# A change to a kernel

A Trainium2 kernel in raw Bass. Each change is traced through the code before it is run; then its result is given, and at the end why.

## The inputs

From the reference program:

~~~python
kernel_name = 'mk_decoder_preln_d1_seqx_r4_9ad3fe'
~~~

The reference program's inputs, by name, type and shape:

~~~text
x: float32 [16, 128, 256]
ctx_1024: float32 [16, 128, 256]
L0_attn_latent_w: float32 [256, 72]
L0_attn_latent_b: float32 [72]
L0_attn_Wd_w: float32 [16, 256, 72]
L0_attn_Wd_b: float32 [16, 72]
L0_attn_out_w: float32 [1152, 256]
L0_attn_out_b: float32 [256]
L0_xattn_w: float32 [1, 1, 256]
L0_xattn_u: float32 [1, 1, 256]
L0_ffn_router_w: float32 [8, 256]
L0_ffn_w_gate: float32 [8, 512, 256]
L0_ffn_w_up: float32 [8, 512, 256]
L0_ffn_w_down: float32 [8, 256, 512]
~~~

## The kernel

This version passes the check below. Parts that the changes do not touch are left out, as marked.

~~~python
import numpy as np
import concourse.bass as bass
from concourse import mybir
from contextlib import ExitStack
B, T, C = 16, 128, 256
H, L = 16, 72
NE, F = 8, 512
GB = 4
NG = B // GB
NU = NG * 16
EPS = 1e-5
TN = B * T
TW = 256
CAP = TN + TW
HW = 128
NT = (2 * TN + NE * (TW - 1)) // TW
NBIG = 2 * TN // TW
NREST = NT - NBIG
PHASES = [-(-(2 * (TN * 3 // 4) - NE * (TW - 1)) // TW), NT]
NX = 4
NQ = L // 8
NB = 2
NK = B // NB
PAIRED = 5
UNITS = ([(k, NB * k + i, hq) for k in range(PAIRED) for hq in range(4) for i in range(NB)]
         + [(k, NB * k + i, hq) for k in range(PAIRED, NK) for i in range(NB) for hq in range(4)])
PER = 4 * NB
PARTS_Q = ((0, 2), (2, 4), (4, 6), (6, 8), (8, 9))
PARTS_O = ((0, 3), (3, 5), (5, 7), (7, 9))
def packing(n):
    return (n // NB, NB) if n < PER * PAIRED else (4 * PAIRED + n - PER * PAIRED, 1)
def packed_upto(b):
    return 1 + max(packing(n)[0] for n, u in enumerate(UNITS) if u[1] == b)
ZTWO = 4 * PAIRED
def z_home(n):
    z, nb = packing(n)
    if nb == NB:
        return z % 2, None, z // 2
    return (z - ZTWO) % 4 // 2, (z - ZTWO) % 2, (z - ZTWO) // 4
def last_of(g):
    return 4 * GB * (g + 1)
def phase(j):
    return sum(j >= z for z in PHASES)
def parts_of(j):
    return 2 if j < NBIG else 1
def parts_before(j):
    return sum(parts_of(i) for i in range(max(j, 0)))
def unit(j, n=0):
    return 2 * j + n if j < NBIG else 2 * NBIG + j - NBIG
def gathered(j):
    return sum(parts_of(i) for i in range(j % NX, j + 1, NX))
STEPS = """
bn.1.0.0.0 ctx.0 bn.1.0.0.2 agg.1.0.0.4 rs.1.0.0.4 nmb.1.0.0.4 xn.1.0.0.0 split xn.1.0.0.2 tx.1.0.0.4.0 tx.1.0.0.4.1 consts kt.0 bn.1.1.0.0
    bn.1.1.0.2 q.0.0 q.0.1 q.0.2 q.0.3 q.0.4 va.0 vb.0 w1.0.0 agg.1.1.0.4
S.0
S.1 rs.1.1.0.4 nmb.1.1.0.4 w2.0.0 N.0 xn.1.1.0.0 N.1 xn.1.1.0.2 w3.0.0 w6.0.0
S.2 T.0 w4.0.0 w5.0.0 tx.1.1.0.4.0 w1.0.1 N.2 q.1.0
S.3 w7.0.0 ctx.1 q.1.1 Y.0 tx.1.1.0.4.1 T.1
S.4 q.1.2 w8.0.0.0 w2.0.1 q.1.3 Y.1 N.3 T.2 w3.0.1 w4.0.1
S.5 q.1.4 w5.0.1 N.4 Y.2 N.5 T.3
S.6 w8.0.0.1 w8.0.0.2 Y.3 w8.0.0.3 xb.2 xb.3 xb.0 T.4 w1.1.0
S.7 T.5 wa.0.0 Y.4
S.8 N.6 N.7 q.2.0 wb.0.0
S.9 T.6 bn.1.2.0.0 w6.0.1 Y.5 w7.0.1 w8.0.1.0 q.2.1 bn.1.2.0.2
S.10 kt.1 T.7 Y.6 q.2.2 N.8 w2.1.0 w3.1.0 Y.7 T.8 N.9 agg.1.2.0.4 rs.1.2.0.4
S.11 va.1 bn.1.3.0.0 ctx.2 vb.1 bn.1.3.0.2
S.12 Y.8 N.10 N.11 w4.1.0 w5.1.0 T.9 agg.1.3.0.4 xb.1 rs.1.3.0.4 w8.0.1.1 w8.0.1.2 w1.1.1 q.2.3 Y.9 N.12 T.10
S.13 w8.0.1.3 wa.0.1
S.14 O.0.0 T.11 Y.10 q.2.4 N.13 wb.0.1 w6.1.0
S.15 O.0.1 T.12 Y.11 w7.1.0 w8.1.0.0 N.14 N.15 Y.12 w2.1.1 O.0.2 T.13
S.16 nmb.1.2.0.4 w3.1.1 w4.1.1 q.3.0 w5.1.1 Y.13 O.0.3 T.14
S.17 w8.1.0.1 q.3.1 N.16 Y.14 O.1.0 O.1.1 w8.1.0.2 w8.1.0.3 w1.2.0 wa.1.0 T.15
S.18 N.17
S.19 T.16 q.3.2 N.18 Y.15 O.1.2 Y.16 xn.1.2.0.0 xn.1.2.0.2 wb.1.0 w6.1.1 w7.1.1 add.0 T.17 w8.1.1.0 O.1.3 tx.1.2.0.4.0 q.3.3 N.19 w2.2.0 T.18
S.20 Y.17
S.21 w3.2.0 w4.2.0 N.20 ctx.3 N.21 tx.1.2.0.4.1 T.19
S.22 w5.2.0 Y.18 w1.2.1 w8.1.1.1 O.2.0 kt.2 q.3.4 N.22 T.20 Y.19 w8.1.1.2 w8.1.1.3
S.23 va.2 vb.2 O.2.1 T.21 Y.20 wa.1.1
S.24 q.4.0 wb.1.1 Y.21 T.22 O.2.2 xb.4 w6.2.0 N.23
S.25 w7.2.0 w8.2.0.0
S.26 q.4.1 xb.5 N.24 Y.22 w2.2.1 T.23 O.2.3 w3.2.1 O.3.0 O.3.1 O.3.2 O.3.3 w4.2.1 w5.2.1 N.25 N.26 add.1 T.24
S.27 Y.23 bn.2.0.0.0 bn.2.0.0.2 agg.2.0.0.4 rs.2.0.0.4 q.4.2 N.27 Y.24 w1.3.0 T.25 q.4.3 nr.0.0.4 sig.0.0.0 w8.2.0.1
S.28 Y.25 w8.2.0.2 x2.0.0.0.0 T.26 sig.0.0.2 w8.2.0.3 wa.2.0 q.4.4
S.29 O.4.0 N.28 Y.26 T.27 x2.0.0.2.0 N.29 out.0.0.4
S.30 O.4.1 bn.3.0.0.0 bn.3.0.0.2 agg.3.0.0.4 wb.2.0 w6.2.1 Y.27 rs.3.0.0.4 T.28
S.31 O.4.2 O.4.3 T.29 nmb.3.0.0.4 xn.3.0.0.0 w7.2.1 w8.2.1.0 xn.3.0.0.2 xd.0.0.4 Y.28
S.32 N.30 w2.3.0 q.5.0 Y.29 N.31 N.32 tx.3.0.0.4.0 w3.3.0 T.30
S.33 O.5.0 w4.3.0 w5.3.0 w1.3.1 q.5.1 Y.30 O.5.1 w8.2.1.1 tx.3.0.0.4.1 w8.2.1.2 T.31
S.34 w8.2.1.3 lg.0.0.4.0 lg.0.0.4.2 Y.31 T.32 lgc.0.0.4 N.33 N.34
S.35 q.5.2 r1.0.0.4 r2.0.0.4 ra.0.0.4 O.5.2 add.2 nmb.1.3.0.4 O.5.3 N.35 T.33 Y.32 xn.1.3.0.0 xn.1.3.0.2 wa.2.1
S.36 r3.0.0.4 rw.0.0.4 r4.0.0.4.0.0 Y.33 N.36 T.34
S.37 q.5.3 Y.34 tx.1.3.0.4.0 T.35 wb.2.1 w6.3.0 w7.3.0
S.38 w8.3.0.0 q.5.4 N.37 N.38 O.6.0 tx.1.3.0.4.1 r4.0.0.4.0.2 Y.35 T.36 O.6.1 O.6.2 w2.3.1 w3.3.1 w8.3.0.1
S.39 r4.0.0.4.1.0 w8.3.0.2 q.6.0 Y.36 T.37
S.40 w4.3.1 O.6.3 r4.0.0.4.1.2 N.39 xb.6 N.40 xb.7 kt.3 O.7.0 Y.37 T.38
S.41 bn.2.1.0.0
S.42 T.39 q.6.1 Y.38
S.43 Y.39 O.7.1 T.40 w5.3.1 N.41 w8.3.0.3 wa.3.0 N.42 O.7.2 O.7.3 q.6.2 add.3 bn.2.1.0.2 agg.2.1.0.4 rs.2.1.0.4 va.3 Y.40 vb.3 N.43 T.41
S.44 nr.1.0.4 T.42 sig.1.0.0 x2.1.0.0.0 sig.1.0.2 x2.1.0.2.0 q.6.3 Y.41 out.1.0.4 wb.3.0 w6.3.1
S.45 N.44 T.43 O.8.0 O.8.1 bn.3.1.0.0 bn.3.1.0.2
S.46 N.45 Y.42 q.6.4 agg.3.1.0.4 O.8.2 O.8.3 rs.3.1.0.4 Y.43 T.44 nmb.3.1.0.4 xn.3.1.0.0 xn.3.1.0.2
S.47 w7.3.1 N.46 w8.3.1.0 O.9.0 O.9.1 O.9.2 Y.44
S.48 add.4 xd.1.0.4 O.9.3 N.47 T.45 tx.3.1.0.4.0 O.10.0 O.10.1 N.48 T.46 w8.3.1.1 w8.3.1.2 w8.3.1.3 q.7.0 Y.45 tx.3.1.0.4.1
S.49 q.7.1 O.10.2 Y.46 lg.1.0.4.0 T.47 lg.1.0.4.2 lgc.1.0.4 O.10.3 wa.3.1 N.49 r1.1.0.4 Y.47 wb.3.1
S.50 r2.1.0.4 T.48 q.7.2
S.51 ra.1.0.4 r3.1.0.4 rw.1.0.4 r4.1.0.4.0.0 T.49
S.52 Y.48 N.50 q.7.3 Y.49 N.51 r4.1.0.4.0.2 O.11.0 O.11.1 N.52 add.5 O.11.2 O.11.3 T.50 r4.1.0.4.1.0 bn.2.2.0.0
S.53 T.51 Y.50
S.54 bn.2.2.0.2 agg.2.2.0.4 q.7.4 T.52 Y.51
S.55 rs.2.2.0.4 nr.2.0.4 N.53 N.54 Y.52 sig.2.0.0 x2.2.0.0.0 sig.2.0.2 x2.2.0.2.0 T.53
S.56 N.55 O.12.0 O.12.1 bn.3.2.0.0 bn.3.2.0.2 agg.3.2.0.4 T.54
S.57 Y.53 O.12.2 rs.3.2.0.4 nmb.3.2.0.4 O.12.3 xn.3.2.0.0 Y.54 xn.3.2.0.2 N.56 T.55 xd.2.0.4 tx.3.2.0.4.0 Y.55 T.56 tx.3.2.0.4.1
S.58 N.57
S.59 lg.2.0.4.0 out.2.0.4 N.58 lg.2.0.4.2 T.57 lgc.2.0.4 r4.1.0.4.1.2 r1.2.0.4 r2.2.0.4
S.60 O.13.0 O.13.1 N.59 ra.2.0.4 r3.2.0.4 N.60 Y.56 rw.2.0.4 O.13.2 r4.2.0.4.0.0 T.58
S.61 p1.0 owh T.59 p2.0 O.13.3 r4.2.0.4.0.2 Y.57
S.62 r4.2.0.4.1.0 Y.58 N.61 r4.2.0.4.1.2 p3.0
S.63 Y.59 add.6 bn.2.3.0.0 ltk.3 agg.2.3.0.2 rs.2.3.0.2 N.62 N.63 T.60 gtk.0 Y.60 nr.3.0.2 sig.3.0.0 x2.3.0.0.1 gtk.1 O.14.0
# ... lines 119 to 230 left out
def schedule():
    order = steps_of(STEPS)
    def emit(*step):
        if step[1] < NT:
            order.append(step)
    def split_w(j, k):
        if j < NBIG:
# ... lines 238 to 240 left out
            elif j + 3 < NT:
# ... lines 242 to 267 left out
    for j in range(NBIG, NT):
# ... lines 269 to 278 left out
    result(NT - 1)
# ... lines 280 to 282 left out
        self.eng, self.met = eng, {}
    def wait_ge(self, sem, value):
        if value > self.met.get(id(sem), 0):
            self.met[id(sem)] = value
            self.eng.wait_ge(sem, value)
def build(nc, x, ctxin, lw, lb, wd, wdb, ow, owh, ob, xw, xu, rw, wf, out, xs, xd):
# ... lines 289 to 299 left out
    def xt_count(*s):
        return sum(z[0] == "tx" and z[1] == s[1] and place[z] <= place[s] for z in place)
    def nth(*s):
        return place[s]
    def before(name, at):
        return sum(s[0] == name for s in ORDER[:at])
    ctx = ExitStack()
    with ctx:
        def sb(name, shape, dt=fp32, stack=ctx):
            return stack.enter_context(nc.sbuf_tensor(name, shape, dt))
        def sem(name):
            return ctx.enter_context(nc.semaphore(name))
# ... lines 312 to 324 left out
        PI = sb("PI", [1, 2 * NT], i32)
        TKS = sb("TKS", [128, NG, 2, GB, 2])
        TK = sb("TK", [128, NT, 2, 2])
# ... lines 328 to 394 left out
        RUN = piece(NE)
        ecap = piece(NE)
        jio = piece(NT)
        big = piece(NT * NE).rearrange("p (j e) -> p j e", e=NE)
        big2 = piece(NT * NE).rearrange("p (j e) -> p j e", e=NE)
        pl = piece(16 * NE).rearrange("p (n e) -> p n e", e=NE)
        pj = piece(8 * NT).rearrange("p (n j) -> p n j", j=NT)
        nhalf = piece(4)
        N2 = 2 * NE
        NB2 = NBIG - PHASES[0]
        bigr = [piece(NT * N2).rearrange("p (j e) -> p j e", e=N2) for _ in range(2)]
        pr = piece(7 * N2).rearrange("p (n e) -> p n e", e=N2)
        rem, twos = piece(NE), piece(NE)
        scal = piece(2)
        pos, half = piece(NT), piece(NT)
        q4 = piece(4 * (NREST + 1)).rearrange("p (n i) -> p n i", i=NREST + 1)
        assert off[0] <= 2640
        rWd = arena[:, 0:2304].rearrange("p (k m r) -> p k m r", k=2, m=NQ)
        rLw = arena[:, 2304:2304 + 2 * L].rearrange("p (k l) -> p k l", k=2)
        mf = EX[:, 0:2, :].rearrange("p a (b s) -> p (a b) s", s=128)
        ut_f = EX[:, 2, 0:128]
        pad = EX[:, 3, 0:144].rearrange("p (a c) -> p a c", c=2)
        xv = x.rearrange("b t c -> t b c")
        ov = out.rearrange("b t c -> t b c")
        outr = out.rearrange("b t c -> (b t) c")
        ep, ev, FA, FB, FC, FD = (arena[:, 518 * i:518 * i + 517] for i in range(6))
        cu, cw = [cxa[:, 1024:1536], cu2[:, 0:512]], [cxa[:, 1536:2048], cu2[:, 512:1024]]
        epv = ep[:, 0:516].rearrange("p (b j) -> p b j", j=129)[:, :, 1:129]
        evv = ev[:, 0:516].rearrange("p (b j) -> p b j", j=129)[:, :, 1:129]
        cuv, cwv = ([a[:, 0:512].rearrange("p (b j) -> p b j", j=128) for a in z] for z in (cu, cw))
        TR2 = PO[:, 1, :]
        trv = TR2.rearrange("p (b j) -> p b j", j=128)
        def fwd(a):
            return a[:, 0:516].rearrange("p (b j) -> p b j", j=129)[:, :, 0:128]
        def bwd(a):
            return a[:, 1:517].rearrange("p (b j) -> p b j", j=129)[:, :, 1:129]
        s_x = [sem(f"x_loaded{g}") for g in range(NG)]
        s_small, s_lw, s_wd, s_ow, s_ctx = sem("small_loaded"), sem("lw_loaded"), sem("wd_loaded"), sem("ow_loaded"), sem("ctx_loaded")
        s_fill = sem("padding_filled")
        s_cpool, s_cact, s_cdve = sem("pool_constants"), sem("act_constants"), sem("dve_constants")
        s_nhalf, s_zero, s_d0, s_padset, s_rowset = sem("power_set"), sem("arena_zeroed"), sem("d0_filled"), sem("padding_set"), sem("zero_row_set")
        s_vown, s_gown = sem("dve_own"), sem("pool_own")
        s_bn, s_ve, s_rstd, s_nmb, s_xn = sem("bn_done"), sem("var_ready"), sem("rstd_ready"), sem("shift_ready"), sem("xn_ready")
        s_tx, s_txhi, s_txlo, s_xt3 = sem("xn_transposed"), sem("xt_hi"), sem("xt_lo"), sem("xt3_ready")
        s_kt, s_kth = sem("keys"), sem("keys_ready")
        s_va, s_v = sem("values"), sem("values_ready")
        s_q, s_qp = sem("queries"), sem("queries_biased")
        s_qd = [sem(f"queries_by_head{i}") for i in range(2)]
        s_S, s_max, s_exp, s_rcp, s_prob = sem("scores"), sem("row_max"), sem("exps"), sem("row_rcp"), sem("probs")
        s_T, s_pt = sem("probs_transposed"), sem("pt_ready")
        s_Y, s_z = sem("mixed"), sem("zt_ready")
        s_zd = [sem(f"z_packed{i}") for i in range(2)]
        s_zh = [[sem(f"z_packed_half{i}{j}") for j in range(2)] for i in range(2)]
        s_owh = sem("ow_by_head_loaded")
        s_O, s_xb, s_add = sem("projected"), sem("x_biased"), sem("x1_added")
        s_wexp, s_evv, s_wcu, s_wcw = sem("ek"), sem("ekv"), sem("cur_k"), sem("cur_kv")
        s_scan, s_wsum, s_wrcp, s_wb, s_wk = sem("scans"), sem("wkv_sums"), sem("wkv_rcp"), sem("wkv_transposed"), sem("wkv_ready")
        s_nr, s_sig, s_ex, s_x2p, s_x2d = sem("half_rstd"), sem("gate"), sem("gated"), sem("x2_by_pool"), sem("x2_by_dve")
        s_lg, s_lgc, s_r2, s_rexp, s_rank, s_run, s_slot, s_wgt = (sem(n) for n in (
            "logits", "logits_copied", "choices", "gate_exps", "ranks", "run_counts", "slots", "weights"))
        s_pe_, s_pr = sem("plan_experts"), sem("plan_rows")
        s_xd = [sem(f"xd_stored{i}") for i in range(5)]
        s_sc = [sem(f"slots_scattered{i}") for i in range(NG)]
        s_out = [sem(f"x2_stored{i}") for i in range(5)]
        s_gtk, s_gw = [sem(f"first_tokens_loaded{i}") for i in range(3)], [sem(f"first_w_loaded{k}") for k in range(3)]
        s_tk = [sem(f"tokens_loaded{i}") for i in range(4)]
        s_wf = [[sem(f"w_loaded{i}_{k}") for k in range(3)] for i in range(2)]
        s_xg = [sem(f"rows_gathered{i}") for i in range(NX)]
        s_whi, s_wlo = [sem(f"w_hi{k}") for k in range(3)], [sem(f"w_lo{k}") for k in range(3)]
        s_tg, s_gthi, s_gtlo = sem("rows_transposed"), sem("gt_hi"), sem("gt_lo")
        s_up, s_silu, s_h, s_hrhi, s_hrlo = sem("gate_up"), sem("silu"), sem("hidden"), sem("hr_hi"), sem("hr_lo")
        s_dn, s_y, s_acc = sem("down"), sem("y_ready"), sem("y_added")
        s_ws = [[sem(f"rest_w_loaded{i}_{k}") for k in range(3)] for i in range(NREST)]
        s_gts = sem("rest_rows_copied")
        POOLC = {n: i + 1 for i, n in enumerate(("ident", "mask", "iota", "ut", "ones"))}
        IDX = len(POOLC) + NG + 4
        ACTC = {n: i + 1 for i, n in enumerate(("lw", "identr", "mask", "ut", "onem", "wd", "ew", "eu"))}
        DVEC = {n: i + 1 for i, n in enumerate(("lw", "wd", "wdb", "ios", "ecap", "jio", "halves", "run"))}
        N_SMALL = 6 * 16
        def xt_bank(kind, g, k):
            return PTB if (kind, g, k) == (1, 0, 1) else TR
        tr_free, last = {}, None
        tr2_free, last2 = {}, None
        xn_free, last_xn = {}, None
        sig_before = {}
        x2_count = {"p": 0, "d": 0}
        x2_at = {}
        for at, s in enumerate(ORDER):
            name, a = s[0], s[1:]
            if name == "wb":
                tr2_free[s] = last2
            if name in ("tx", "kt", "r3") or name == "va" or (name == "lg" and a[3] == 0):
                tr_free[s] = last
            if name == "tx" and xt_bank(a[0], a[1], a[4]) is TR:
                last = (s_txlo if a[0] == 1 else s_xt3, xt_count(*s))
            elif name == "kt":
                last = (s_kth, nth(*s))
            elif name == "vb":
                last = (s_v, nth(*s))
            elif name == "wb":
                last2 = (s_wk, nth(*s))
            elif name == "lgc":
                last = (s_lgc, nth(*s))
            elif name == "r3":
                last = (s_run, nth(*s))
            elif name == "x2":
                who = "d" if a[3] else "p"
                x2_count[who] += 1
                x2_at[a[0], a[2]] = (s_x2d if a[3] else s_x2p, x2_count[who])
            elif name == "nmb":
                xn_free[a[0], a[1], a[2]] = last_xn
                last_xn = a
            elif name == "nr":
                sig_before[s] = before("sig", at)
        def tk_loaded(j):
            return (s_gtk[j], 16) if j < 3 else (s_tk[j % 4], 16 * (j // 4 + (j % 4 == 3)))
        def q_tiles(k, i):
            return NQ * k + PARTS_Q[i][1]
        def q_loaded(k):
            return 16 * NQ * (k // 2 + 1)
        def q_upto(g):
            return max(nth(*s) for s in ORDER if s[0] == "q" and s[1] // 2 == g)
        def sync_program(e):
            sp = Waits(e)
            x_load = lambda g: e.dma_start(X[:, GB * g:GB * g + GB, :], xv[:, GB * g:GB * g + GB, :]).then_inc(s_x[g], 16)
            x_load(0)
            e.dma_start(rLw, lw).then_inc(s_lw, 16)
            e.dma_start(rWd, wd).then_inc(s_wd, 16)
            sp.wait_ge(s_wd, 16)
            x_load(1)
            def load_ctx(g):
                if g:
                    sp.wait_ge(s_evv, nth("w1", g - 1, 1))
                e.dma_start(CX, ctxin[:, :, GB * g:GB * (g + 1), :]).then_inc(s_ctx, 16)
                if g == 0:
                    e.dma_start(Ow[:, :, :], ow).then_inc(s_ow, 16)
                    sp.wait_ge(s_padset, 2)
                    for k in range(2):
                        e.dma_start(xs.rearrange("(a p r) c -> a p (r c)", a=2, p=128)[k], EX[:, 3, 0:144]).then_inc(s_fill, 16)
                    sp.wait_ge(s_rowset, 1)
                    e.dma_start(xd[TN:TN + 1, :], WK[0][0:1, 0, :]).then_inc(s_fill, 16)
                    x_load(2)
                    x_load(3)
            def queries_by_head(k, i):
                sp.wait_ge(s_qp, q_tiles(k, i))
                if k > 1:
                    sp.wait_ge(s_S, PER * (k - 1))
                for m in range(*PARTS_Q[i]):
                    e.dma_start(qT[k % 2][m:m + L - NQ + 1:NQ, :, :], qP[:, m, :]).then_inc(s_qd[k % 2], 16)
            def pack_z(n):
                k, b, hq = UNITS[n]
                z, nb = packing(n)
                if b < B - 1 and (nb == 1 or b % NB == NB - 1):
                    sp.wait_ge(s_z, n + 1)
                    sp.wait_ge(s_O, 4 * NB * (k - 1))
# ... lines 550 to 555 left out
            def load_ow_by_head():
                sp.wait_ge(s_S, PER * (NK - 1))
                e.dma_start(qT[0][:, 4:16, :], owh[:, 0:12, :]).then_inc(s_owh, 16)
                e.dma_start(qT[0][:, 0:4, :], owh[:, 12:16, :]).then_inc(s_owh, 16)
            def store_x2(g, b0, nb):
                for b in range(b0, b0 + nb, 2):
                    sp.wait_ge(*x2_at[g, b])
                lo, hi = GB * g + b0, GB * g + b0 + nb
                e.dma_start(ov[:, lo:hi, :], X[:, lo:hi, :]).then_inc(s_out[g + b0 // 2], 16)
            def store_xn(g, b0, nb):
                sp.wait_ge(s_xn, 2 * nth("xn", 3, g, b0, nb - 2))
                r0 = T * (GB * g + b0)
                e.dma_start(xd[r0:r0 + T * nb, :].rearrange("(b t) c -> t b c", t=T), XN[:, b0:b0 + nb, :]).then_inc(s_xd[g + b0 // 2], 16)
            def load_rest_w(j, k):
                r, (a, b) = j - NBIG, PARTS[k]
                sp.wait_ge(s_pe_, phase(j) + 1)
                if r == 0:
                    sp.wait_ge(s_z, NU)
                    sp.wait_ge(s_O, 4 * B)
                elif r < 3:
                    sp.wait_ge(s_whi[k], NBIG - 2 + r)
                    sp.wait_ge(s_wlo[k], NBIG - 2 + r)
                else:
                    sp.wait_ge(s_dn, NBIG - 1 if r < 5 else NBIG)
                v = e.value_load(PI[0:1, j:j + 1], min_val=0, max_val=NE - 1)
                e.dma_start(WL[r][:, a:b], wf[bass.ds(v, 1), :, a:b].rearrange("a p n -> (a p) n")).then_inc(s_ws[r][k], 16)
            def load_w(j, k):
                i, (a, b) = j % 2, PARTS[k]
                sp.wait_ge(s_pe_, phase(j) + 1)
                if i:
                    sp.wait_ge(s_S, NU)
                    sp.wait_ge(s_O, 4 * B - 1)
                else:
                    sp.wait_ge(s_wb, total["wb"])
                    sp.wait_ge(s_scan, 4 * total["w5"])
                    sp.wait_ge(s_wsum, 5 * total["wa"])
                if j > 1:
                    sp.wait_ge(s_whi[k], j - 1)
                    sp.wait_ge(s_wlo[k], j - 1)
                v = e.value_load(PI[0:1, j:j + 1], min_val=0, max_val=NE - 1)
                e.dma_start(WR[i][:, a:b], wf[bass.ds(v, 1), :, a:b].rearrange("a p n -> (a p) n")).then_inc(s_wf[i][k], 16)
            def load_tk(j):
                sp.wait_ge(s_pr, phase(j) + 1)
                for i in range(3 + phase(j)):
                    sp.wait_ge(s_sc[i], SCATTERS)
                sp.wait_ge(s_fill, 48)
                if j > 6:
                    sp.wait_ge(*tk_loaded(j - 4))
                v = e.value_load(PI[0:1, NT + j:NT + j + 1], min_val=0, max_val=NE * CAP - TW)
                if j < NBIG:
                    e.dma_start(TK[:, j, :, :], xs[bass.ds(v, TW), :].rearrange("(p a) c -> p a c", a=2)).then_inc(s_tk[j % 4], 16)
                else:
                    e.dma_start(TK[:, j, 0, :], xs[bass.ds(v, HW), :]).then_inc(s_tk[j % 4], 16)
            for name, *a in steps_of(SYNC_STEPS):
                if name == "ctx":
                    load_ctx(*a)
                elif name == "q":
                    queries_by_head(*a)
                elif name == "Y":
                    pack_z(*a)
                elif name == "owh":
                    load_ow_by_head()
                elif name == "out":
                    store_x2(*a)
                elif name == "xd":
                    store_xn(*a)
                elif name == "lw" and a[0] >= NBIG:
                    load_rest_w(*a)
                elif name == "lw":
                    load_w(*a)
                elif name == "ltk":
                    load_tk(*a)
            sp.wait_ge(s_acc, 16 * parts_before(NT))
            for i in range(NG):
                sp.wait_ge(s_sc[i], SCATTERS)
            for i in range(5):
                sp.wait_ge(s_out[i], 16)
                sp.wait_ge(s_xd[i], 16)
        def tensor_program(e):
            pe = Waits(e)
            def mm3(o, lt, rt_, start, stop, skip=False):
                for n, (a, b) in enumerate(((0, 0), (0, 1), (1, 0))):
                    r = e.matmul(o, lt(a), rt_(b), start=start and n == 0, stop=stop and n == 2, skip_group_check=skip)
                return r
            def tr_wait(*s):
                if tr_free[s]:
                    pe.wait_ge(*tr_free[s])
            def tr2_wait(*s):
                if tr2_free[s]:
                    pe.wait_ge(*tr2_free[s])
            def transpose_xn(kind, g, b0, nb, k):
                pe.wait_ge(s_xn, 2 * nth("xn", kind, g, b0, nb - 2))
                pe.wait_ge(s_cpool, POOLC["ident"])
                bank = xt_bank(kind, g, k)
                if bank is TR:
                    tr_wait("tx", kind, g, b0, nb, k)
                for b in range(b0, b0 + nb):
                    p = e.transpose(bank[:, 128 * b:128 * b + 128], XN[:, b, 128 * k:128 * k + 128], ident[:, :])
                p.then_inc(s_tx, 1)
            def keys(g):
                xnT = xnTs[g % 2]
                pe.wait_ge(s_txlo, xt_count("tx", 1, g, 0, GB, 1))
                pe.wait_ge(s_cact, ACTC["lw"])
                pe.wait_ge(s_cdve, DVEC["lw"])
                tr_wait("kt", g)
                for k in range(2):
                    p = mm3(TR[0:L, :], lambda a: Lw[:, a, k, :], lambda a: xnT[:, a, k, :], k == 0, k == 1)
                p.then_inc(s_kt, 1)
            def values(g):
                pe.wait_ge(s_kth, nth("kt", g))
                tr_wait("va", g)
                for b in range(GB):
                    p = e.transpose(TR[:, L * b:L * b + L], KT[g % 2][:, 128 * b:128 * b + 128], ident[0:L, 0:L])
                p.then_inc(s_va, 1)
            def queries(k, i):
                g = k // 2
                xnT = xnTs[g % 2]
                pe.wait_ge(s_cact, ACTC["wd"])
                pe.wait_ge(s_cdve, DVEC["wd"])
                pe.wait_ge(s_txlo, xt_count("tx", 1, g, 0, GB, 1))
                if i or k:
                    pe.wait_ge(s_qp, q_tiles(k, i - 1) if i else q_tiles(k - 1, len(PARTS_Q) - 1))
                c = 256 * (k % 2)
                for m in range(*PARTS_Q[i]):
                    o = 256 * (m - PARTS_Q[i][0])
                    for k_ in range(2):
                        p = mm3(QB[:, o:o + 256], lambda a: Wd[:, a, k_, m, :], lambda a: xnT[:, a, k_, c:c + 256], k_ == 0, k_ == 1)
                p.then_inc(s_q, 1)
            def scores(n):
                k, b, hq = UNITS[n]
                g, S = b // GB, SB[n % 2]
                c, r = 128 * (b % NB), 128 * (b % GB)
                pe.wait_ge(s_cact, ACTC["mask"])
                pe.wait_ge(s_exp, 4 * (n - 1))
                e.matmul(S[:, :], identr[:, :], maskr[:, :, :].rearrange("p a b -> p (a b)"), start=True, stop=False, skip_group_check=True)
                pe.wait_ge(s_qd[k % 2], q_loaded(k))
                pe.wait_ge(s_kth, nth("kt", g))
                for j in range(4):
                    p = e.matmul(S[:, 128 * j:128 * j + 128], qT[k % 2][:, 4 * hq + j, c:c + 128], KT[g % 2][:, r:r + 128],
                                 start=False, stop=True, skip_group_check=True)
                p.then_inc(s_S, 1)
            def transpose_probs(n):
                pe.wait_ge(s_prob, n + 1)
# ... lines 699 to 759 left out
            def transpose_rows(j):
# ... lines 761 to 767 left out
                m = parts_of(j)
# ... lines 769 to 804 left out
            def rest_down(j):
# ... lines 806 to 808 left out
                pe.wait_ge(s_y, parts_before(j - 1))
                for fc in range(4):
                    p = e.matmul(PO[:, j % 2, 0:C], HS[j % 2][:, fc, :], dn[:, fc, :], start=fc == 0, stop=fc == 3)
                p.then_inc(s_dn, 1)
            def down(j):
# ... lines 814 to 817 left out
                pe.wait_ge(s_y, 2 * (j - 1))
# ... lines 819 to 823 left out
                p.then_inc(s_dn, 1)
            for name, *a in steps_of(TENSOR_STEPS):
# ... lines 826 to 857 left out
                elif name == "dn":
                    down(*a)
        def scalar_program(e):
# ... lines 861 to 932 left out
                ac.wait_ge(s_wcu, n - 1)
                e.activation(epv, CX[:, k], ACT.Exp).then_inc(s_wexp, 1)
            def ctx_cur(g, k):
                n = nth("w2", g, k)
                ac.wait_ge(s_wexp, n)
                ac.wait_ge(s_wb, n - 2)
                ac.wait_ge(s_cact, ACTC["eu"])
                e.activation(cuv[k], epv, ACT.Copy, scale=xus[:, k:k + 1]).then_inc(s_wcu, 1)
            def ctx_cur_v(g, k):
                n = nth("w4", g, k)
                ac.wait_ge(s_evv, n)
                ac.wait_ge(s_wb, n - 2)
                e.activation(cwv[k], evv, ACT.Copy, scale=xus[:, k:k + 1]).then_inc(s_wcw, 1)
            def wkv_out(g, k):
                ac.wait_ge(s_wb, nth("wb", g, k))
                ac.wait_ge(s_fill, 48)
                if g >= 2:
                    ac.wait_ge(s_ex, nth(*[s for s in ORDER if s[0] == "x2" and s[1] == g - 2][-1]))
                e.activation(WK[g % 2][:, :, 128 * k:128 * k + 128], trv, ACT.Copy, scale=0.5).then_inc(s_wk, 1)
            def gate(g, b0, b):
                nb = 4 if g < NG - 1 else 2
                ac.wait_ge(s_nr, 2 * nth("nr", g, b0, nb))
                ac.wait_ge(s_fill, 48)
                ac.wait_ge(s_cact, ACTC["ut"])
                if (g - 1, b) in x2_at:
                    ac.wait_ge(*x2_at[g - 1, b])
                for b_ in (b, b + 1):
                    e.activation(EX[:, b_, :], X[:, GB * g + b_, :], ACT.Tanh, bias=mr[:, b_ - b0:b_ - b0 + 1], scale=nr[:, b_ - b0:b_ - b0 + 1]).then_inc(s_sig, 1)
            def gate_exps(g, b0, nb):
                n = nth("r2", g, b0, nb)
                E2 = rt[:, 8:10, 0:nb, :]
                ac.wait_ge(s_r2, n)
                e.activation(E2, E2, ACT.Exp).then_inc(s_rexp, 1)
            def w_hi(j, k):
                i, (a, b) = j % 2, PARTS[k]
                if j == 0:
                    ac.wait_ge(s_gw[k], 16)
                else:
                    ac.wait_ge(s_wf[i][k], 16 * (j // 2 + i))
                if j == 0:
                    ac.wait_ge(s_q, total["q"])
                elif j == 1:
                    ac.wait_ge(s_Y, NU)
                elif k == 2:
                    ac.wait_ge(s_dn, j - 1)
                else:
                    ac.wait_ge(s_up, 4 * (j - 1))
                e.activation(WF[i][:, 0, a:b], WR[i][:, a:b], ACT.Copy).then_inc(s_whi[k], 1)
            def rows_hi(j):
                ac.wait_ge(s_tg, j + 1)
                ac.wait_ge(s_up, 2 * unit(j - 1))
                if j >= NBIG:
                    e.activation(GS[j % 2][:, :, :], TG[:, 0:C].rearrange("p (k t) -> p k t", k=2), ACT.Copy).then_inc(s_gts, 1)
                    return
                e.activation(GT[j % 2][:, 0, :, :], TG[:, :].rearrange("p (k t) -> p k t", k=2), ACT.Copy).then_inc(s_gthi, 1)
            def silu(j, n):
                u = unit(j, n)
                ac.wait_ge(s_up, 2 * u + 1)
                ac.wait_ge(s_h, u - 1)
                e.activation(SG[u % 2][:, :], GP[u % 2][:, :], ACT.Silu).then_inc(s_silu, 1)
            def hidden_hi(j, n):
                ac.wait_ge(s_h, 2 * j + n + 1)
                ac.wait_ge(s_dn, j - 1)
                if j < 2:
                    ac.wait_ge(s_O, 4 * B)
                e.activation(HR[j % 2][:, 0, 2 * n:2 * n + 2, :], HF[n][:, :].rearrange("p (f t) -> p f t", f=2), ACT.Copy).then_inc(s_hrhi, 1)
            def weigh(j):
                ac.wait_ge(s_dn, j + 1)
                ac.wait_ge(*tk_loaded(j))
                if j > 1:
                    ac.wait_ge(s_acc, 16 * parts_before(j - 1))
                for a_ in range(parts_of(j)):
                    e.activation(Y[j % 2][:, a_, :], PO[:, j % 2, C * a_:C * a_ + C], ACT.Copy, scale=TK[:, j, a_, 1:2]).then_inc(s_y, 1)
            for name, *a in steps_of(SCALAR_STEPS):
                if name == "consts":
                    constants()
                elif name == "xn":
                    normalise(*a)
                elif name == "tx":
                    xt_hi(*a)
                elif name == "kt":
                    copy_keys(*a)
                elif name == "q":
                    copy_queries(*a)
                elif name == "S":
                    exps(*a)
                elif name == "T":
                    copy_probs(*a)
                elif name == "w1":
                    ctx_exp(*a)
                elif name == "w2":
                    ctx_cur(*a)
                elif name == "w4":
                    ctx_cur_v(*a)
                elif name == "wb":
                    wkv_out(*a)
                elif name == "sig":
                    gate(*a)
                elif name == "r2":
                    gate_exps(*a)
                elif name == "sw":
                    w_hi(*a)
                elif name == "tg":
                    rows_hi(*a)
                elif name == "si":
                    silu(*a)
                elif name == "sh":
                    hidden_hi(*a)
                elif name == "dn":
                    weigh(*a)
        def vector_program(e):
            ve_ = Waits(e)
            own = [0]
            def mark(i):
                own[0] += 1
                i.then_inc(s_vown, 1)
                return own[0]
            def done(i):
                ve_.wait_ge(s_vown, mark(i))
            def sub_lo(o, src, hi):
                return e.tensor_tensor(o, src, hi.bitcast(fp32), ALU.subtract)
            def split_weights():
                ve_.wait_ge(s_cact, ACTC["lw"])
                sub_lo(Lw[:, 1], rLw, Lw[:, 0]).then_inc(s_cdve, 1)
                ve_.wait_ge(s_cact, ACTC["wd"])
                flat = lambda a: a.rearrange("p k m r -> p (k m r)")
                e.scalar_tensor_tensor(out=flat(Wd[:, 1]), in0=flat(rWd), scalar=0.25, in1=flat(Wd[:, 0].bitcast(fp32)),
                                       op0=ALU.mult, op1=ALU.subtract).then_inc(s_cdve, 1)
            def constants():
                ve_.wait_ge(s_small, N_SMALL)
                e.tensor_scalar(wdb_s, wdb_s, 0.25, None, ALU.mult).then_inc(s_cdve, 1)
                ve_.wait_ge(s_cpool, POOLC["iota"])
                e.tensor_copy(ios, io.bitcast(i32)).then_inc(s_cdve, 1)
                ve_.wait_ge(s_cpool, IDX)
                e.tensor_copy(ecap, pl[:, 0, :].bitcast(i32)).then_inc(s_cdve, 1)
                e.tensor_copy(jio, pj[:, 0, :].bitcast(i32)).then_inc(s_cdve, 1)
                e.tensor_copy(q4[:, 2:4, :], q4[:, 0:2, :].bitcast(i32)).then_inc(s_cdve, 1)
                e.tensor_copy(RUN, pl[:, 0, :].bitcast(i32)).then_inc(s_cdve, 1)
            def bn(kind, g, b0, q):
                if kind == 1:
                    ve_.wait_ge(s_x[g], 16)
# ... lines 1074 to 1249 left out
            def plan_rows():
# ... lines 1251 to 1259 left out
                e.tensor_copy(PI[0:1, NT:NT + n], rs).then_inc(s_pr, 1)
            pairs_odds, tops, bases, ones = (pr[0:1, n, :] for n in range(4))
            by_kind = lambda a: a.rearrange("p (c e) -> p c e", c=2)
            n2 = NT - PHASES[0]
# ... lines 1264 to 1279 left out
            def last_tiles():
# ... lines 1281 to 1300 left out
                e.tensor_copy(PI[0:1, PHASES[0]:NT], rows).then_inc(s_pe_, 1)
            def last_rows():
# ... lines 1303 to 1317 left out
                e.tensor_copy(PI[0:1, NT + PHASES[0]:2 * NT], rows).then_inc(s_pr, 1)
# ... lines 1319 to 1330 left out
            def rest_hidden(j):
# ... lines 1332 to 1334 left out
                ve_.wait_ge(s_dn, j - 1)
# ... lines 1336 to 1414 left out
        def gpsimd_program(e):
# ... lines 1416 to 1436 left out
            e.iota(pj[:, 0, :].bitcast(i32), pattern=[[1, NT]], base=0, channel_multiplier=0).then_inc(s_cpool, 1)
# ... lines 1438 to 1441 left out
            e.memset(pad[:, :, 0:1].bitcast(i32), TN).then_inc(s_padset, 1)
# ... lines 1443 to 1463 left out
            def add_bias(i):
                xb = X[:, 2 * i:2 * i + 2, :]
                po.wait_ge(s_xn, 2 * nth("xn", 1, i // 2, 0, 2))
                po.wait_ge(s_small, N_SMALL)
                e.tensor_tensor(xb, xb, obb.unsqueeze(1).broadcast_to([128, 2, C]), ALU.add).then_inc(s_xb, 1)
            def add_den(g, k, n):
                c = cuv[k]
                po.wait_ge(s_scan, 4 * (n - 1) + 2)
                po.wait_ge(s_wcu, n)
                e.tensor_tensor(c, c, fwd(FA), ALU.add).then_inc(s_wsum, 1)
                po.wait_ge(s_wsum, 5 * (n - 1) + 1)
                e.tensor_tensor(c, c, bwd(FB), ALU.add).then_inc(s_wsum, 1)
            def add_num(g, k, n):
                c = cwv[k]
                po.wait_ge(s_scan, 4 * n)
                po.wait_ge(s_wcw, n)
                e.tensor_tensor(c, c, fwd(FC), ALU.add).then_inc(s_wsum, 1)
                po.wait_ge(s_wsum, 5 * (n - 1) + 3)
                e.tensor_tensor(c, c, bwd(FD), ALU.add).then_inc(s_wsum, 1)
            def wkv(g, k, n):
                po.wait_ge(s_wrcp, 4 * n)
                po.wait_ge(s_wsum, 5 * (n - 1) + 4)
                e.tensor_tensor(cwv[k], cwv[k], cuv[k], ALU.mult).then_inc(s_wsum, 1)
            def add_x2(g, b0, b, quick):
                if not quick:
                    xb = X[:, GB * g + b:GB * g + b + 2, :]
                    po.wait_ge(s_ex, nth("x2", g, b0, b, quick))
                    e.tensor_tensor(xb, xb, EX[:, b:b + 2, :], ALU.add).then_inc(s_x2p, 1)
            def scatter_slots(g, b0, nb, c, q):
                n = nth("r3", g, b0, nb)
                po.wait_ge(s_slot, n)
                po.wait_ge(s_wgt, n)
                po.wait_ge(s_cpool, IDX)
                po.wait_ge(s_fill, 48)
                for b in (b0 + q, b0 + q + 1):
                    e.indirect_dma_start(xs, bass.IndirectOffsetOnAxis(ap=SL[:, g, c, b:b + 1], axis=0),
                                         TKS[:, g, c, b, :], None).then_inc(s_sc[g], 16)
            def gather_rows(j):
                i = j % NX
                po.wait_ge(*tk_loaded(j))
                for d in range(5 if phase(j) else 3):
                    po.wait_ge(s_xd[d], 16)
                po.wait_ge(s_fill, 48)
                po.wait_ge(s_wb, total["wb"])
                po.wait_ge(s_wsum, 5 * total["wa"])
                if j >= NX:
                    po.wait_ge(s_tg, j - NX + 1)
                for a_ in range(parts_of(j)):
                    e.indirect_dma_start(XG[i][:, a_, :], None, xd[0:(TN * 3 // 4, TN + 1)[phase(j)], :],
                                         bass.IndirectOffsetOnAxis(ap=TK[:, j, a_, 0:1].bitcast(i32), axis=0)).then_inc(s_xg[i], 16)
            def load_first_w(j, k):
                a, b = PARTS[k]
                po.wait_ge(s_pe_, 1)
                po.wait_ge(s_wb, total["wb"])
                po.wait_ge(s_scan, 4 * total["w5"])
                po.wait_ge(s_wsum, 5 * total["wa"])
                v = e.value_load(PI[0:1, j:j + 1], min_val=0, max_val=NE - 1)
                e.dma_start(WR[0][:, a:b], wf[bass.ds(v, 1), :, a:b].rearrange("a p n -> (a p) n")).then_inc(s_gw[k], 16)
            def load_first_tk(j):
                po.wait_ge(s_pr, 1)
                for i in range(3):
                    po.wait_ge(s_sc[i], SCATTERS)
                po.wait_ge(s_fill, 48)
                v = e.value_load(PI[0:1, NT + j:NT + j + 1], min_val=0, max_val=NE * CAP - TW)
                e.dma_start(TK[:, j, :, :], xs[bass.ds(v, TW), :].rearrange("(p a) c -> p a c", a=2)).then_inc(s_gtk[j], 16)
            def add_out(j):
                po.wait_ge(s_y, parts_before(j + 1))
# ... lines 1531 to 1537 stand in the diff
            zeroed = False
            for s in steps_of(GPSIMD_STEPS):
                name, a = s[0], s[1:]
                if name == "q" and not zeroed:
                    zero_arena()
                    zeroed = True
                if name == "rs":
                    rstd(*a)
                elif name == "N":
                    probs(*a)
                elif name == "xb":
                    add_bias(*a)
                elif name == "w6":
                    add_den(*a, nth(*s))
                elif name == "w7":
                    add_num(*a, nth(*s))
                elif name == "wa":
                    wkv(*a, nth(*s))
                elif name == "x2":
                    add_x2(*a)
                elif name == "r4":
                    scatter_slots(*a)
                elif name == "gw":
                    load_first_w(*a)
                elif name == "gtk":
                    load_first_tk(*a)
                elif name == "lxg":
                    gather_rows(*a)
                elif name == "ao":
                    add_out(*a)
        PARTS = ((0, 1024), (1024, 2048), (2048, 3072))
        SCATTERS = 16 * 2 * GB
        block = ctx.enter_context(nc.Block())
        @block.sync
        def _(eng):
            sync_program(eng)
        @block.tensor
        def _(eng):
            tensor_program(eng)
        @block.vector
        def _(eng):
            vector_program(eng)
        @block.scalar
        def _(eng):
            scalar_program(eng)
        @block.gpsimd
        def _(eng):
            gpsimd_program(eng)
def _lay(inputs):
    g = {k: np.asarray(v) for k, v in inputs.items()}
    wg = g["L0_ffn_w_gate"].transpose(0, 2, 1).reshape(NE, 2, 128, F).transpose(0, 2, 1, 3).reshape(NE, 128, 2 * F)
    wu = g["L0_ffn_w_up"].transpose(0, 2, 1).reshape(NE, 2, 128, F).transpose(0, 2, 1, 3).reshape(NE, 128, 2 * F)
    wn = g["L0_ffn_w_down"].transpose(0, 2, 1).reshape(NE, 4, 128, C).transpose(0, 2, 1, 3).reshape(NE, 128, 4 * C)
    a = {
        "x": g["x"], "ctxin": g["ctx_1024"].transpose(2, 0, 1).reshape(2, 128, B, T).transpose(1, 0, 2, 3),
        "lw": g["L0_attn_latent_w"].reshape(2, 128, L).transpose(1, 0, 2),
        "lb": g["L0_attn_latent_b"],
        "wd": g["L0_attn_Wd_w"].reshape(H, 2, 128, 8, NQ).transpose(2, 1, 4, 3, 0).reshape(128, 2, NQ, 128),
        "wdb": g["L0_attn_Wd_b"].reshape(H, 8, NQ).transpose(1, 0, 2).reshape(128, NQ),
        "ow": g["L0_attn_out_w"].reshape(4, 4, 8, NQ, C).transpose(0, 2, 1, 3, 4).reshape(128, NQ, C),
        "owh": g["L0_attn_out_w"].reshape(H, L, C).transpose(1, 0, 2),
        "ob": g["L0_attn_out_b"],
        "xw": g["L0_xattn_w"].reshape(2, 128).T,
        "xu": g["L0_xattn_u"].reshape(2, 128).T,
        "rw": g["L0_ffn_router_w"].T.reshape(2, 128, NE).transpose(1, 0, 2).reshape(128, 2 * NE),
        "wf": np.concatenate([wg, wu, wn], axis=2),
    }
    return {k: np.ascontiguousarray(v) for k, v in a.items()}
def kernel(**inputs):
    import concourse.bacc as bacc
    from concourse.bass_utils import run_bass_kernel_spmd as run
# ... lines 1609 to 1613 left out
    xd = nc.dram_tensor("xd", (TN + 1, C), mybir.dt.float32, kind="Internal").ap()
# ... lines 1615 to 1617 left out
~~~

## The check

Each version is built for the chip and then run in the instruction-level simulator with its race detector on. The run must end, and the outputs must be finite and agree with the reference within bounds. A version can fail by a data race, a semaphore race, a deadlock, NaN or inf, wrong values, a read of memory that it has not written, or a refusal by the build. The simulator fills memory that was never written with NaN and refuses most reads of bytes that still belong to an earlier tile.

## Change 1, to the kernel above

~~~diff
--- before.py
+++ after.py
@@ -1531,7 +1531,8 @@
                 for d in range(5):
                     if d < 3 or ORDER.index(("out", NG - 1, 2 * (d - 3), 2)) < ORDER.index(("ao", j)):
                         po.wait_ge(s_out[d], 16)
-                po.wait_ge(s_acc, 16 * parts_before(j))
+                if j not in (20, 21, 22):
+                    po.wait_ge(s_acc, 16 * parts_before(j))
                 for a_ in range(parts_of(j)):
                     e.indirect_dma_start(outr, bass.IndirectOffsetOnAxis(ap=TK[:, j, a_, 0:1].bitcast(i32), axis=0), Y[j % 2][:, a_, :], None,
                                          bounds_check=TN - 1, oob_is_err=False, compute_op=ALU.add).then_inc(s_acc, 16)
~~~

### Trace

1. The diff has one hunk, in `add_out(j)` on the GpSimd queue. `po.wait_ge(s_acc, 16 * parts_before(j))` is skipped for j = 20, 21, 22. It touches semaphore `s_acc`, DRAM `out` (through `outr`), and the order of the accumulating scatters that read `Y[j % 2]` and `TK[:, j, a_, 0:1]`.

2. Constants. TN = 16·128 = 2048; NE = 8; TW = 256. NT = (4096 + 8·255)//256 = 6136//256 = 23. NBIG = 4096//256 = 16. NREST = 7. Tiles 0..15 have two parts and 16..22 have one. parts_before(20) = 32 + 4 = 36, parts_before(21) = 37, parts_before(22) = 38, parts_before(23) = 39. So the removed waits are 576, 592 and 608 on `s_acc`; the last three tiles are affected.

3. What did the removed wait order? Each `indirect_dma_start(outr, ..., compute_op=ALU.add)` reads and rewrites rows of `out`. With the wait, tile j's scatter starts only after all scatters of tiles below j have landed. Each token goes to two experts ("2 * TN" assignments), so a token's row appears in two tiles. The Trainium skill's DMA page says an accumulate reads its destination and writes later, nothing holds the bytes in between, and the earlier DMA's semaphore must be awaited. Same queue gives these accumulates no order.

4. Do other waits order it? `add_out(j)` first has `po.wait_ge(s_y, parts_before(j + 1))`. `s_y` comes from `weigh(j)`, which for j > 1 has `ac.wait_ge(s_acc, 16 * parts_before(j - 1))`. For j = 20: `weigh(20)` waits s_acc ≥ 16·parts_before(19) = 16·35 = 560, so tiles 0..18 are done. Tile 19's scatter (16 increments, 560 to 576) remains unordered against tile 20's. For j = 21: `weigh(21)` waits for 576. Is 576 reachable while tile 19 is incomplete, with tile 20's increments filling in?

5. Count for j = 21. At that time scatters issued are tiles 0..20, total 37 parts, 592. `weigh(21)` needs 576 of 592, and tiles 19 and 20 can both be in flight, each climbing by ones on its engines. Sixteen of the 32 outstanding increments suffice, so 576 may be met by a mixture, or by tile 20 entirely. That makes `ac.wait_ge(s_acc, 576)` a wait different increments can meet. The skill's page on the 16-count says exactly this of two DMAs in flight sharing one semaphore. Before the change, tile 20 was issued only after 576, so the wait was unambiguous.

6. Consequence of step 5: `weigh(21)` rewrites `Y[1]`, which tile 19's scatter reads; the wait no longer proves that read finished. `weigh(22)` waits for 592 with tiles 20 and 21 in flight, likewise for `Y[0]`.

7. Do the rows overlap on the data? Tiles 19 and 20 may belong to one expert or two. A token's two choices are different experts, and rows within one expert are distinct. Tiles 16..22 are the odd remainders, one per expert at most in the usual case; padding rows hold token TN = 2048, dropped by `bounds_check=TN - 1, oob_is_err=False`. With seven possible remainders of experts, tiles 19 and 20 can be different experts and share a token. The deciding plan lines are left out. A checker that treats the indirect destination as the whole `outr` reports the pair regardless; one that uses actual rows needs a shared token. About 128 rows each from 2048 tokens gives shared tokens plausibly.

8. Could tiles 20..22 be wholly padding? Sum over experts of ceil at half-tiles: NT is an upper bound for the worst routing. With real counts, the tiles in use depend on data; unused final tiles would carry TN everywhere and be dropped. `HW` = 128 for a rest tile, and 16 big tiles plus 7 rest hold 16·256+7·128 = 4992 slots for 4096 assignments, 896 spare. Typical rounding of eight experts to 128 wastes about 8·64 = 512, so about 36 halves are used of 39, with about 4 to 8 odd halves. How unpaired pairs overflow is in lines left out. The very choice of 20, 21, 22 suggests the question of emptiness, but no printed line proves these rows are all TN.

9. Even if the rows were empty, step 5 stands: the `s_acc` count is shared by concurrent DMAs and `weigh` waits inside that range. Is a wait by the tail safe? `sp.wait_ge(s_acc, 16 * parts_before(NT))` = 624 is the full sum, so it closes and no deadlock arises. `weigh(20)` at 560 also closes: tile 19 was issued only after `16 * parts_before(19)` = 560.

10. Ranking. Unordered accumulates between tiles 19 and 20 come up first in time, as tile 20 is issued with only `s_y` behind it; this needs overlapping destinations. The ambiguous `s_acc` wait in `weigh(21)` follows on any data, if tile 20 is issued before 19 completes, and no printed wait prevents that. Lost additions are a further risk. The forecast is failure, with the data race on `out` weighed slightly against the semaphore race: the latter rests on counts alone, without needing shared rows, and is certain from the printed lines.

Verdict before the run: it fails with a semaphore race (chance of passing: 6 in 100).

### Result

The version failed with a semaphore race.

~~~text
SemaphoreRace: Activation (I-8056) waits for semaphore $230 y_added >= 576, which can be met by Pool (I-8904) (incremented it to 576) and also by Pool (I-8908) (incremented it to 592): on hardware the wait may pass after either.
~~~

## Why change 1 failed

Another version passed the same check. Against the failing version (the hunks that bear on the fault; one other is left out):

~~~diff
--- before.py
+++ after.py
@@ -45,6 +45,8 @@
     return 2 if j < NBIG else 1
 def parts_before(j):
     return sum(parts_of(i) for i in range(max(j, 0)))
+def par(j):
+    return sum(parts_of(i) for i in range(j - 2, -1, -2))
 def unit(j, n=0):
     return 2 * j + n if j < NBIG else 2 * NBIG + j - NBIG
 def gathered(j):
@@ -463,7 +465,7 @@
         s_whi, s_wlo = [sem(f"w_hi{k}") for k in range(3)], [sem(f"w_lo{k}") for k in range(3)]
         s_tg, s_gthi, s_gtlo = sem("rows_transposed"), sem("gt_hi"), sem("gt_lo")
         s_up, s_silu, s_h, s_hrhi, s_hrlo = sem("gate_up"), sem("silu"), sem("hidden"), sem("hr_hi"), sem("hr_lo")
-        s_dn, s_y, s_acc = sem("down"), sem("y_ready"), sem("y_added")
+        s_dn, s_y, s_acc = sem("down"), sem("y_ready"), [sem("y_added_even"), sem("y_added_odd")]
         s_ws = [[sem(f"rest_w_loaded{i}_{k}") for k in range(3)] for i in range(NREST)]
         s_gts = sem("rest_rows_copied")
         POOLC = {n: i + 1 for i, n in enumerate(("ident", "mask", "iota", "ut", "ones"))}
@@ -1000,7 +1003,7 @@
                 ac.wait_ge(s_dn, j + 1)
                 ac.wait_ge(*tk_loaded(j))
                 if j > 1:
-                    ac.wait_ge(s_acc, 16 * parts_before(j - 1))
+                    ac.wait_ge(s_acc[j % 2], 16 * par(j))
                 for a_ in range(parts_of(j)):
                     e.activation(Y[j % 2][:, a_, :], PO[:, j % 2, C * a_:C * a_ + C], ACT.Copy, scale=TK[:, j, a_, 1:2]).then_inc(s_y, 1)
             for name, *a in steps_of(SCALAR_STEPS):
@@ -1531,11 +1534,13 @@
                 for d in range(5):
                     if d < 3 or ORDER.index(("out", NG - 1, 2 * (d - 3), 2)) < ORDER.index(("ao", j)):
                         po.wait_ge(s_out[d], 16)
-                if j not in (20, 21, 22):
-                    po.wait_ge(s_acc, 16 * parts_before(j))
+                if j > 1 and j not in (20, 21, 22):
+                    po.wait_ge(s_acc[j % 2], 16 * par(j))
+                if j > 0 and j not in (20, 21, 22):
+                    po.wait_ge(s_acc[1 - j % 2], 16 * par(j + 1))
                 for a_ in range(parts_of(j)):
                     e.indirect_dma_start(outr, bass.IndirectOffsetOnAxis(ap=TK[:, j, a_, 0:1].bitcast(i32), axis=0), Y[j % 2][:, a_, :], None,
-                                         bounds_check=TN - 1, oob_is_err=False, compute_op=ALU.add).then_inc(s_acc, 16)
+                                         bounds_check=TN - 1, oob_is_err=False, compute_op=ALU.add).then_inc(s_acc[j % 2], 16)
             zeroed = False
             for s in steps_of(GPSIMD_STEPS):
                 name, a = s[0], s[1:]
~~~

`add_out(20)` no longer waits for `s_acc`; its first wait is `s_y` at `parts_before(21)` = 37. That needs `weigh(20)`, which waits only for 16·35 = 560, so tiles 19 and 20 can both be in flight on one semaphore. `weigh(21)` waits for 16·36 = 576, meant to show that tile 19 has read `Y[1]`. The message names that wait and the increments to 576 and 592, by count likely tiles 19 and 20.

The rule comes from the message; the Trainium skill's DMA page supports it: with two DMAs in flight on one semaphore, the later one's completions can fill the count. The removed wait protected it in the passing kernel.

The repair splits `s_acc` by parity. `weigh(21)` then waits for `s_acc[1]` at 16·`par(21)` = 288, and tile 21, the next on that semaphore, is issued only after `weigh(21)`. This truly cures the wait.

On a chip, `weigh(21)` could overwrite `Y[1]` while tile 19's scatter reads it (not run). The repair still leaves the accumulates of tiles 19 and 20 unordered, and by that page additions can be lost if they share a row. The checker's pass does not settle that.

The trace in hindsight. The forecast was right. Step 5 decided it: 576 in `weigh(21)` against 592 issued, with tiles 19 and 20 together in flight. The recount gives 36, 37, 38 and 39 parts, 560 and 624, as written. Step 10's ranking of the `out` accumulates "first in time" is not what was reported; the message names the wait on `y_added`. The accumulates found unordered in steps 3 and 4 remain unordered in the passing version, a fault where they share a row, and that version's pass shows that this check raised no objection to them on these inputs. Steps 7 and 8 rested on left-out plan lines and guesses about which rows are padding; the result leaves that open.

To carry over. When a wait between DMAs that share a semaphore is removed, recount every other wait on it for increments newly in flight, including waits on other engines that guard buffer reuse. Per-buffer semaphores cure that count, but do not order accumulates into the same DRAM rows.
